# A change to a kernel

A Trainium2 kernel in raw Bass. Each change is traced through the code before it is run; then its result is given, and at the end why.

## The inputs

The reference program's inputs, by name, type and shape:

~~~text
L0_attn_x: float32 [8, 512, 256]
L0_attn_ln_gamma: float32 [256]
L0_attn_ln_beta: float32 [256]
L0_attn_W_in: float32 [1024, 256]
L0_attn_conv_w: float32 [512, 1, 4]
L0_attn_conv_b: float32 [512]
L0_attn_W_out: float32 [256, 512]
L0_attn_A: float32 [16, 16]
L0_attn_Bm: float32 [16, 512]
L0_attn_Cm: float32 [16, 512]
L0_ffn_w1: float32 [8, 256, 1024]
L0_ffn_b1: float32 [8, 1024]
L0_ffn_w2: float32 [8, 1024, 256]
L0_ffn_b2: float32 [8, 256]
L0_ffn_wr: float32 [256, 8]
L0_ffn_br: float32 [8]
L0_c: float32 [8, 256]
L0_wmod: float32 [256, 1536]
~~~

## The kernel

This version passes the check below. Parts that the changes do not touch are left out, as marked.

~~~python
from contextlib import ExitStack
import concourse.bass as bass
from concourse import mybir
F32 = mybir.dt.float32
BF16 = mybir.dt.bfloat16
I32 = mybir.dt.int32
ALU = mybir.AluOpType
ACT = mybir.ActivationFunctionType
AX = mybir.AxisListType
P = 128
EPS = 1e-5
class Step:
    TURN = 1
    def __init__(self, turns, plus):
        self.turns, self.plus = turns, plus
        self.place = plus % self.TURN
        self.turn = turns + plus // self.TURN if plus >= self.TURN else turns
        self.n = turns * self.TURN + plus
    def __add__(self, k):
        return type(self)(self.turns, self.plus + k)
class Batch(Step):
    TURN = 2
class Tile(Step):
    TURN = 4
def bcast(ap, axis, n):
    ap = ap.unsqueeze(axis)
    shape = list(ap.shape)
    shape[axis] = n
    return ap.to_broadcast(shape)
def adaln_mamba_moe(nc, x, gamma, beta, W_in, W_inT, conv_w, conv_b, W_outT, A, AT, BmT, Cm,
                    w1, b1, w2, b2, wr, br, cT, wmod, out):
    B, L, D = x.shape
    T = B * L
    DI = W_outT.shape[0]
    NS = A.shape[0]
    E, _, FF = w1.shape
    KD = D // P
    KC = DI // P
    KF = FF // P
    JT = L // P
    NT = T // P
    CH = P // NS
    NC = L // CH
    LEVELS = NC.bit_length() - 1
    TAPS = conv_w.shape[2]
    SLOTS = (T - E) // P + E
    NM = wmod.shape[1] // D
    GB = (NM - 1) * D
    WE = KD * FF
    FAR = 2 * T
    table = nc.dram_tensor("token_rows", [T, 3 * D], F32).ap()
    mod_dram = nc.dram_tensor("mod_rows", [B, NM * D], F32).ap()
    gb_dram = nc.dram_tensor("gb_rows", [B, D], F32).ap()
    bias_dram = nc.dram_tensor("bias_parts", [3, E * (FF + D)], BF16).ap()
    ctx = ExitStack()
    with ctx:
        def sb(name, shape, dt=F32):
            return ctx.enter_context(nc.sbuf_tensor(name, shape, dt))
        def sem(name):
            return ctx.enter_context(nc.semaphore(name))
# ... lines 61 to 63 left out
        w_out = proj[:, 2048:3072].rearrange("p (k n) -> p k n", k=KC)
# ... lines 65 to 67 left out
        mod_post = mods[:, 1024:2560].rearrange("p (b v d) -> p b v d", b=2, v=3)
        h_sb = mods[:, 2560:3584].rearrange("p (j d) -> p j d", j=JT)
        xn_sb = mods[:, 3584:4608].rearrange("p (j d) -> p j d", j=JT)
        xh = sb("xh", [P, 2, JT, D])
        trans = sb("trans", [P, 2 * KD * L])
        xnT = trans[:, 0:1024].rearrange("p (k t) -> p k t", k=KD)
        h2T = trans[:, 1024:2048].rearrange("p (k t) -> p k t", k=KD)
        y_sb = sb("y_sb", [P, KC, L])
        rec = sb("rec", [P, JT, 2 * D])
        g_in = sb("g_in", [P, KD, NS])
        own_row = sb("own_row", [P, CH])
        ident = sb("ident", [P, P])
# ... lines 80 to 84 left out
        gb_col = cols[:, 0:4].rearrange("p (v k) -> p v k", v=2)
# ... lines 86 to 90 left out
        stat = sb("stat", [P, 2, JT, 6])
        stat_c = sb("stat_c", [P, JT, 6])
        mr = sb("mr", [P, 3, 2, JT])
        tmp = sb("tmp", [P, 4, JT])
        const4 = sb("const4", [P, 5, JT])
        half4, inv4, quart4, eps4, mhalf4 = (const4[:, i, :] for i in range(5))
        lt_tok = sb("lt_tok", [P, P], BF16)
        lt_et = sb("lt_et", [P, 2, 2 * P], BF16)
        ones_bf = sb("ones_bf", [P, P], BF16)
# ... lines 100 to 107 left out
        v_sb = experts[0:NS, E - 1, DI:DI + L]
# ... lines 109 to 115 left out
        NB = E * (FF + D) // P
# ... lines 117 to 143 left out
        bias = proj[0:3, :].bitcast(BF16)
# ... lines 145 to 151 left out
        banks = [ctx.enter_context(nc.psum_tensor(f"bank{i}", [P, 512], F32)) for i in range(8)]
        ROT, ROTN = 2, 4
        OUT0 = 6
        rot = [banks[ROT + i][:, :] for i in range(ROTN)]
        state_ps = banks[1]
        ld_w, ld_small, ld_wmod = sem("ld_w"), sem("ld_small"), sem("ld_wmod")
        ld_x = [sem(f"ld_x{i}") for i in range(2)]
# ... lines 159 to 165 left out
        stats_x, stats_h, stats_p = sem("stats_x"), sem("stats_h"), sem("stats_p")
        norm_x, norm_h, norm_p = sem("norm_x"), sem("norm_h"), sem("norm_p")
        h_done, xn_done, xh_done = sem("h_done"), sem("xn_done"), sem("xh_done")
        xn_trans, xnT_done = sem("xn_trans"), sem("xnT_done")
        v_ps, v_done, loc_ps = sem("v_ps"), sem("v_done"), sem("loc_ps")
# ... lines 171 to 174 left out
        so_ps, t_done, y_done = sem("so_ps"), sem("t_done"), sem("y_done")
        op_ps, op_read, x1_done, h2_done = sem("op_ps"), sem("op_read"), sem("x1_done"), sem("h2_done")
        h2_trans, h2T_done, lg_ps, lg_done = (sem("h2_trans"), sem("h2T_done"), sem("lg_ps"),
                                              sem("lg_done"))
# ... lines 179 to 186 left out
        def batches(eng, step):
            step(Batch(0, 0), first=True, last=False)
            with eng.Fori(0, B // 2 - 1) as r:
                step(Batch(r, 1), first=False, last=False)
                step(Batch(r, 2), first=False, last=False)
            step(Batch(B // 2 - 1, 1), first=False, last=True)
        def tiles(eng, step):
            turns = (SLOTS - 1) // Tile.TURN
            with eng.Fori(0, turns) as r:
                for p in range(1, Tile.TURN + 1):
                    step(Tile(r, 0) + p)
            for k in range(turns * Tile.TURN + 1, SLOTS):
                step(Tile(0, 0) + k)
        def is_last(k):
            return isinstance(k.n, int) and k.n == SLOTS - 1
        FIRST_TILE, LAST_TILE = Tile(0, 0), Tile(0, 0) + (SLOTS - 1)
        def hold(eng, s, value):
            eng.wait_ge(s, value)
            eng.sem_inc(held, 1)
        AHEAD = 1
        def start_ahead(eng, *sems):
            for s in sems:
                eng.sem_inc(s, AHEAD)
        MOD_READY = 15
        BIAS_READY = 20
        POWERS_READY = 35
        N_CONST = 23
        NORM = 10
        HOT_READY, DIFF_READY, CNTB_READY, LO_READY, INDEX_READY = 5, 8, 11, 32, 40
        SCAN = LEVELS + 4
        block = ctx.enter_context(nc.Block())
        @block.sync
        def _(sp):
            x_v = x.rearrange("b (j p) d -> b p j d", p=P)
            start_ahead(sp, st_rec)
            def load_in(b):
                sp.dma_start(x_sb[:, b.place], x_v[b.n]).then_inc(ld_x[b.place], 16)
            def load_mod_in(b):
                sp.dma_start(mod_in[:, b.place].rearrange("p v d -> p (v d)"),
                             mod_dram[b.n, 0:2 * D].partition_broadcast(P)).then_inc(ld_x[b.place], 16)
            def load_mod_post(b):
                sp.dma_start(mod_post[:, b.place].rearrange("p v d -> p (v d)"),
                             mod_dram[b.n, 2 * D:GB].partition_broadcast(P)).then_inc(ld_mp[b.place], 16)
            def store_rows(b):
                sp.wait_ge(h2_done, 2 * JT * b.n + 2 * JT)
                sp.dma_start(table.rearrange("(b j p) n -> b p j n", p=P, j=JT)[b.n, :, :, 0:2 * D],
                             rec[:, :, :]).then_inc(st_rec, 16)
# ... lines 234 to 267 left out
            def step(i, first, last):
                if first:
                    return
                if not last:
                    sp.wait_ge(xh_done, 2 * i.n)
                    load_in(i + 1)
                    load_mod_in(i + 1)
                store_rows(i + -1)
                if not last:
                    load_mod_post(i + 1)
            batches(sp, step)
            store_rows(Batch(B // 2 - 1, 1))
            sp.wait_ge(y_done, KC * B)
            sp.wait_ge(so_ps, KC * B)
            for e in (E - 2, E - 1):
                sp.dma_start(experts[:, e, 0:WE].rearrange("p (k n) -> p k n", k=KD),
                             w1[e].rearrange("(k p) n -> p k n", p=P)).then_inc(ld_ex[e], 16)
                sp.dma_start(experts[:, e, WE:].rearrange("p (k n) -> p k n", k=KF),
                             w2[e].rearrange("(k p) n -> p k n", p=P)).then_inc(ld_ex[e], 16)
            sp.wait_ge(op_ps, JT * B)
            sp.wait_ge(st_bias, 16)
            sp.dma_start(bias[:, 0:E * (FF + D)], bias_dram).then_inc(ld_bias, 16)
        @block.scalar
        def _(act):
            start_ahead(act, hid_done, hidT_a)
            for e in range(E - 2):
                act.dma_start(experts[:, e, 0:WE].rearrange("p (k n) -> p k n", k=KD),
                              w1[e].rearrange("(k p) n -> p k n", p=P)).then_inc(ld_ex[e], 16)
                act.dma_start(experts[:, e, WE:].rearrange("p (k n) -> p k n", k=KF),
                              w2[e].rearrange("(k p) n -> p k n", p=P)).then_inc(ld_ex[e], 16)
            act.wait_ge(ld_wmod, 32)
            act.activation(silc[:, 1], silc[:, 0], ACT.Sigmoid).then_inc(su_a, 1)
            act.wait_ge(ld_small, 16 * 12)
            def trans_out(b):
                for k in range(KD):
                    act.wait_ge(xn_trans, KD * b.n + k + 1)
                    act.activation(xnT[:, k, :], banks[k][:, :], ACT.Identity, bias=gb_col[:, 1, k:k + 1],
                                   scale=gb_col[:, 0, k:k + 1]).then_inc(xnT_done, 1)
            def v_out(b):
                act.wait_ge(v_ps, b.n + 1)
                act.activation(v_sb, banks[0][0:NS, :], ACT.Copy).then_inc(v_done, 1)
            def h2_out(b):
                for k in range(KD):
                    act.wait_ge(h2_trans, AHEAD + KD * b.n + k + 1)
                    act.activation(h2T[:, k, :], banks[k][:, :], ACT.Copy).then_inc(h2T_done, 1)
            def step(i, first, last):
                trans_out(i)
                v_out(i)
                for j in range(KC):
                    if not first:
                        act.wait_ge(y_done, KC * (i + -1).n + j + 1)
                    act.wait_ge(xz_ps, 2 * KC * i.n + j + 1)
                    act.activation(zg[:, j, :], rot[j], ACT.Sigmoid).then_inc(zg_done, 1)
                for j in range(KC):
                    act.wait_ge(xz_ps, 2 * KC * i.n + KC + j + 1)
                    act.activation(conv[:, j, :], rot[j], ACT.Identity, bias=cb[:, j:j + 1],
                                   scale=cw[:, j, TAPS - 1:TAPS]).then_inc(tap0_done, 1)
                for j in range(KC):
                    act.wait_ge(conv_done, 3 * KC * i.n + 3 * j + 3)
                    act.activation(conv[:, j, :], conv[:, j, :], ACT.Silu).then_inc(silu_done, 1)
                if not first:
                    h2_out(i + -1)
            batches(act, step)
            h2_out(Batch(B // 2 - 1, 1))
            act.wait_ge(ro_d, DIFF_READY)
            act.activation(r_gate, r_dif, ACT.Sigmoid).then_inc(ro_a, 1)
            def gelu(k):
                for h in range(2):
                    if not k is FIRST_TILE:
                        act.wait_ge(t2_ps, AHEAD + 2 * (k + -1).n)
                    act.wait_ge(f1_ps, 2 * k.n + h + 1)
                    act.activation(hid[:, k.place % 2, 512 * h:512 * h + 512], banks[1 + 2 * (k.place % 2) + h][:, :],
                                   ACT.Gelu).then_inc(hid_done, 1)
            def hidT_low(k):
                act.wait_ge(t2_ps, AHEAD + 2 * k.n + 1)
                act.activation(hidT[:, 0:4, :].rearrange("p i t -> p (i t)"), banks[5][:, :],
                               ACT.Copy).then_inc(hidT_a, 1)
            gelu(FIRST_TILE)
            def tile(k):
                hidT_low(k + -1)
                gelu(k)
# ... lines 349 to 351 left out
        def _(pool):
            made = [0]
            def const(ins):
                made[0] += 1
                ins.then_inc(cst, 1)
                pool.wait_ge(cst, made[0])
# ... lines 358 to 360 left out
                                     base=-NS * (CH - 1), pattern=[[NS, CH]], channel_multiplier=1))
            const(pool.affine_select(out=own_row[:, :], in_=own_row[:, :], compare_op=ALU.is_ge, fill=0.0,
                                     base=NS * CH - 1, pattern=[[-NS, CH]], channel_multiplier=-1))
            for i, v in enumerate((0.5, 1.0 / D, 0.25, EPS, -0.5)):
                const(pool.memset(const4[:, i, :], v))
            const(pool.memset(ident[:, :], 0.0))
            const(pool.affine_select(out=ident[:, :], in_=ident[:, :], compare_op=ALU.not_equal, fill=1.0,
# ... lines 368 to 381 left out
                                allow_small_or_imprecise_dtypes=True))
            const(pool.memset(r_e[:, 0, E:E + 1], float(T)))
            assert made[0] == N_CONST
            def norm(b, st, out, ready, sem):
                me, qe, mo, qo = (st[:, :, c] for c in (1, 2, 4, 5))
                s, d, q, v = (tmp[:, c, :] for c in range(4))
                steps = [0]
                def op(o, a, b_, f):
                    steps[0] += 1
                    pool.tensor_tensor(o, a, b_, f).then_inc(sem, 1)
                def so_far():
                    pool.wait_ge(sem, NORM * b.n + steps[0])
                pool.wait_ge(ready, JT * b.n + JT)
                op(s, me, mo, ALU.add)
                op(d, me, mo, ALU.subtract)
                op(q, qe, qo, ALU.add)
                so_far()
                op(out[:, 0, :], s, half4, ALU.mult)
                op(d, d, d, ALU.mult)
                op(q, q, inv4, ALU.mult)
                so_far()
                op(d, d, quart4, ALU.mult)
                op(q, q, eps4, ALU.add)
                so_far()
                op(v, d, q, ALU.add)
                so_far()
                op(out[:, 1, :], v, mhalf4, ALU.pow)
                so_far()
                assert steps[0] == NORM
            def norms_in(b):
                norm(b, stat[:, 0], mr[:, 0], stats_x, norm_x)
                norm(b, stat[:, 1], mr[:, 1], stats_h, norm_h)
            def residual(b, first):
                pool.wait_ge(ld_mp[b.place], 16 * (b.turn + 1))
                pool.wait_ge(h_done, 2 * JT * b.n + 2 * JT)
                if not first:
                    pool.wait_ge(x1_done, (b + -1).n)
                pool.tensor_tensor(xh[:, b.place], h_sb, bcast(mod_post[:, b.place, 0, :], 1, JT),
                                   ALU.mult).then_inc(xh_done, 1)
                pool.wait_ge(xh_done, 2 * b.n + 1)
                pool.tensor_tensor(xh[:, b.place], xh[:, b.place], x_sb[:, b.place],
                                   ALU.add).then_inc(xh_done, 1)
            norms_in(Batch(0, 0))
            residual(Batch(0, 0), True)
            def step(i, first, last):
                if not last:
                    norms_in(i + 1)
                if not first:
                    norm(i + -1, stat_c, mr[:, 2], stats_p, norm_p)
                pool.wait_ge(op_ps, JT * i.n)
                for j in range(KC):
                    pool.wait_ge(zg_done, KC * i.n + j + 1)
                    pool.wait_ge(t_done, KC * i.n + j + 1)
                    pool.tensor_tensor(y_sb[:, j, :], conv[:, j, :], zg[:, j, :],
                                       ALU.mult).then_inc(y_done, 1)
                if not last:
                    residual(i + 1, first)
            batches(pool, step)
            norm(Batch(B // 2 - 1, 1), stat_c, mr[:, 2], stats_p, norm_p)
            pool.wait_ge(st_rec, AHEAD + 16 * B)
            pool.wait_ge(st_mod, 16 * (2 + B))
            pool.wait_ge(ro_d, INDEX_READY)
            def gather(k):
                pool.tensor_copy(idx_k[:, k.place, :],
                                 idx_i[:, :, bass.ds(k.n, 1)].rearrange("p v o -> p (v o)")).then_inc(idx_done, 1)
                hold(pool, idx_done, k.n + 1)
                pool.indirect_dma_start(
                    out=rows[:, k.place, :], out_offset=None, in_=table,
                    in_offset=bass.IndirectOffsetOnAxis(ap=idx_k[:, k.place, 0:1], axis=0)).then_inc(got[k.place], 16)
            def scatter(k):
                hold(pool, res_done, AHEAD + k.n + 1)
                pool.indirect_dma_start(
                    out=out.rearrange("b l d -> (b l) d"),
                    out_offset=bass.IndirectOffsetOnAxis(ap=idx_k[:, k.place, 1:2], axis=0),
                    in_=res[:, k.place, :], in_offset=None,
                    bounds_check=T - 1, oob_is_err=False).then_inc(put[k.place], 16)
            def turn(k):
                scatter(k)
                hold(pool, put[k.place], 16 * (k.turn + 1))
                gather(k + Tile.TURN)
# ... lines 462 to 474 left out
        def _(dve):
            chained = [0]
            def link(ins, s=su_d):
                chained[0] += 1
                ins.then_inc(s, 1)
                dve.wait_ge(s, chained[0])
# ... lines 481 to 517 left out
            def stats_in(b):
                dve.wait_ge(ld_x[b.place], 32 * (b.turn + 1))
                for j in range(JT):
                    dve.bn_stats(stat[:, 0, j, :], x_sb[:, b.place, j, :]).then_inc(stats_x, 1)
            def modulate(b):
                dve.wait_ge(xh_done, 2 * b.n)
                dve.wait_ge(norm_x, NORM * (b.n + 1))
                for j in range(JT):
                    dve.scalar_tensor_tensor(h_sb[:, j, :], x_sb[:, b.place, j, :], mr[:, 0, 0, j:j + 1],
                                             mod_in[:, b.place, 1, :], ALU.subtract, ALU.mult).then_inc(h_done, 1)
                for j in range(JT):
                    dve.wait_ge(h_done, 2 * JT * b.n + j + 1)
                    dve.scalar_tensor_tensor(h_sb[:, j, :], h_sb[:, j, :], mr[:, 0, 1, j:j + 1],
                                             mod_in[:, b.place, 0, :], ALU.mult, ALU.add).then_inc(h_done, 1)
                for j in range(JT):
                    dve.wait_ge(h_done, 2 * JT * b.n + JT + j + 1)
                    dve.bn_stats(stat[:, 1, j, :], h_sb[:, j, :]).then_inc(stats_h, 1)
            def normalize(b):
                dve.wait_ge(xn_trans, KD * b.n)
                dve.wait_ge(norm_h, NORM * (b.n + 1))
                for j in range(JT):
                    dve.tensor_scalar(xn_sb[:, j, :], h_sb[:, j, :], mr[:, 1, 0, j:j + 1],
                                      mr[:, 1, 1, j:j + 1], ALU.subtract, ALU.mult).then_inc(xn_done, 1)
            def taps(i, j):
                dve.wait_ge(tap0_done, KC * i.n + j + 1)
                for d in range(1, TAPS):
                    if d > 1:
                        dve.wait_ge(conv_done, 3 * KC * i.n + 3 * j + d - 1)
                    dve.scalar_tensor_tensor(conv[:, j, d:], rot[j][:, 0:L - d],
                                             cw[:, j, TAPS - 1 - d:TAPS - d], conv[:, j, d:],
                                             ALU.mult, ALU.add).then_inc(conv_done, 1)
            def chunk_states(i):
                dve.wait_ge(so_ps, KC * i.n)
                dve.wait_ge(loc_ps, i.n + 1)
                dve.tensor_copy(l_state[:, :], state_ps[:, 0:NC]).then_inc(scan_done, 1)
                dve.tensor_copy(e_state[:, :], state_ps[0:NS, 0:NC]).then_inc(scan_done, 1)
            def double(i, lv):
                m = 1 << lv
                dve.wait_ge(scan_ps, (LEVELS + 1) * i.n + lv + 1)
                dve.tensor_tensor(e_state[:, m:], e_state[:, m:], state_ps[0:NS, NC:2 * NC - m],
                                  ALU.add).then_inc(scan_done, 1)
            def all_states(i):
                dve.wait_ge(scan_ps, (LEVELS + 1) * (i.n + 1))
                dve.tensor_tensor(l_state[:, 1:], l_state[:, 1:], state_ps[:, 2 * NC:3 * NC - 1],
                                  ALU.add).then_inc(scan_done, 1)
                dve.wait_ge(scan_done, SCAN * i.n + LEVELS + 3)
                dve.tensor_tensor(spread.rearrange("p (c t) -> p c t", t=CH), bcast(l_state[:, :], 2, CH),
                                  bcast(own_row[:, :], 1, NC), ALU.mult).then_inc(scan_done, 1)
            def add_states(i, j):
                dve.wait_ge(silu_done, KC * i.n + j + 1)
                dve.wait_ge(so_ps, KC * i.n + j + 1)
                dve.tensor_tensor(conv[:, j, :], conv[:, j, :], rot[j], ALU.add).then_inc(t_done, 1)
            def residual_out(b):
                dve.wait_ge(st_rec, AHEAD + 16 * b.n)
                dve.wait_ge(h2_trans, AHEAD + KD * b.n)
                for j in range(JT):
                    dve.wait_ge(op_ps, JT * b.n + j + 1)
                    dve.tensor_tensor(rec[:, j, D:], banks[OUT0 + j % 2][:, 0:D], mod_post[:, b.place, 0, :],
                                      ALU.mult).then_inc(op_read, 1)
                dve.wait_ge(xh_done, 2 * b.n + 2)
                dve.wait_ge(op_read, JT * b.n + JT)
                dve.tensor_tensor(rec[:, :, D:], rec[:, :, D:], xh[:, b.place], ALU.add).then_inc(x1_done, 1)
                dve.wait_ge(x1_done, b.n + 1)
                for j in range(JT):
                    dve.bn_stats(stat_c[:, j, :], rec[:, j, D:]).then_inc(stats_p, 1)
            def modulate_out(b):
                dve.wait_ge(norm_p, NORM * (b.n + 1))
                for j in range(JT):
                    dve.scalar_tensor_tensor(rec[:, j, 0:D], rec[:, j, D:], mr[:, 2, 0, j:j + 1],
                                             mod_post[:, b.place, 2, :], ALU.subtract, ALU.mult).then_inc(h2_done, 1)
                for j in range(JT):
                    dve.wait_ge(h2_done, 2 * JT * b.n + j + 1)
                    dve.scalar_tensor_tensor(rec[:, j, 0:D], rec[:, j, 0:D], mr[:, 2, 1, j:j + 1],
                                             mod_post[:, b.place, 1, :], ALU.mult, ALU.add).then_inc(h2_done, 1)
            def keep_logits(b):
                dve.wait_ge(lg_ps, b.n + 1)
                dve.tensor_tensor(logits[:, bass.ds(b.n * JT, JT), :],
                                  banks[OUT0][:, 0:JT * E].rearrange("p (j e) -> p j e", j=JT),
                                  bcast(br_sb[:, :], 1, JT), ALU.add).then_inc(lg_done, 1)
            stats_in(Batch(0, 0))
            modulate(Batch(0, 0))
            normalize(Batch(0, 0))
            dve.wait_ge(st_bias, 16)
            def step(i, first, last):
                chunk_states(i)
                if not last:
                    stats_in(i + 1)
                double(i, 0)
                if not last:
                    modulate(i + 1)
                double(i, 1)
                taps(i, 0)
                double(i, 2)
                taps(i, 1)
                double(i, 3)
                if not last:
                    normalize(i + 1)
                double(i, 4)
                taps(i, 2)
                double(i, 5)
                taps(i, 3)
                all_states(i)
                if not first:
                    residual_out(i + -1)
                add_states(i, 0)
                add_states(i, 1)
                if not first:
                    modulate_out(i + -1)
                add_states(i, 2)
                add_states(i, 3)
                if not first:
                    keep_logits(i + -1)
            batches(dve, step)
# ... lines 631 to 634 left out
            def route(ins):
                link(ins, ro_d)
# ... lines 637 to 696 left out
            def hT_out(k):
                dve.wait_ge(t1_ps, k.n + 1)
                dve.tensor_copy(hT[:, k.place % 2].rearrange("p k t -> p (k t)"), banks[0][:, 0:D]).then_inc(hT_done, 1)
            def hidT_high(k):
                dve.wait_ge(t2_ps, AHEAD + 2 * k.n + 2)
                dve.tensor_copy(hidT[:, 4:8, :].rearrange("p i t -> p (i t)"), banks[6][:, :]).then_inc(hidT_d, 1)
            def finish(k):
                dve.wait_ge(f2_ps, k.n + 1)
                dve.scalar_tensor_tensor(res[:, k.place, :], banks[7][:, 0:D], inv[:, 1, bass.ds(k.n, 1)],
                                         rows[:, k.place, 2 * D:], ALU.mult, ALU.mult).then_inc(gated, 1)
                dve.wait_ge(gated, AHEAD + k.n + 1)
                dve.tensor_tensor(res[:, k.place, :], res[:, k.place, :], rows[:, k.place, D:2 * D],
                                  ALU.add).then_inc(res_done, 1)
            hT_out(FIRST_TILE)
            hT_out(FIRST_TILE + 1)
            def tile(k):
                hidT_high(k + -1)
                if not is_last(k):
                    hT_out(k + 1)
                finish(k + -1)
# ... lines 717 to 720 left out
        def _(pe):
# ... lines 722 to 741 left out
            for lv in range(1, LEVELS):
                pe.wait_ge(su_d, BIAS_READY + CH + 1 + lv)
                pe.matmul(banks[4][0:NS, 0:NS], dbl[:, lv - 1, 1], dbl[:, lv - 1, 0], start=True, stop=True)
                pe.matmul(banks[4][0:NS, NS:2 * NS], dbl[:, lv - 1, 0], dbl[:, lv - 1, 1],
                          start=True, stop=True).then_inc(su_p, 1)
            pe.wait_ge(su_d, POWERS_READY)
            pe.wait_ge(ld_w, 32)
            pe.wait_ge(ld_cm, 16 * CH)
            pe.wait_ge(cst, N_CONST)
            def xn_transpose(b):
                for k in range(KD):
                    for j in range(JT):
                        if k == 0:
                            pe.wait_ge(xn_done, JT * b.n + j + 1)
                        tr = pe.transpose(banks[k][:, j * P:(j + 1) * P], xn_sb[:, j, k * P:(k + 1) * P], ident[:, :])
                    tr.then_inc(xn_trans, 1)
            def state_inputs(b):
                pe.wait_ge(xnT_done, KD * (b.n + 1))
                for k in range(KD):
                    mm = pe.matmul(banks[0][0:NS, :], g_in[:, k, :], xnT[:, k, :], start=(k == 0), stop=(k == KD - 1))
                mm.then_inc(v_ps, 1)
            def local_states(b):
                pe.wait_ge(v_done, b.n + 1)
                for s in range(CH):
                    mm = pe.matmul(state_ps[:, 0:NC], powers[:, 0, (s + 1) * NS:(s + 1) * NS + P], v_sb[:, s::CH],
                                   start=(s == 0), stop=(s == CH - 1))
                mm.then_inc(loc_ps, 1)
            def project(b, j, is_x):
                c = j * P + (0 if is_x else DI)
                for k in range(KD):
                    mm = pe.matmul(rot[j], w_in[:, k, c:c + P], xnT[:, k, :], start=(k == 0), stop=(k == KD - 1))
                mm.then_inc(xz_ps, 1)
            def double(i, lv):
                m = 1 << lv
                hold(pe, scan_done, SCAN * i.n + 2 + lv)
                pe.matmul(state_ps[0:NS, NC:2 * NC - m], dbl[:, lv, 0], e_state[:, 0:NC - m],
                          start=True, stop=True).then_inc(scan_ps, 1)
            def carry_states(i):
                pe.wait_ge(scan_done, SCAN * i.n + 2 + LEVELS)
                pe.matmul(state_ps[:, 2 * NC:3 * NC - 1], powers[:, 0, 0:CH * NS], e_state[:, 0:NC - 1],
                          start=True, stop=True).then_inc(scan_ps, 1)
            def state_out(i, j):
                if j == 0:
                    pe.wait_ge(scan_done, SCAN * (i.n + 1))
                pe.wait_ge(conv_done, 3 * KC * i.n + 3 * j + 3)
                pe.matmul(rot[j], cm_t[:, j * P:(j + 1) * P], spread, start=True, stop=True).then_inc(so_ps, 1)
            def project_out(b, j):
                if j == 0:
                    pe.wait_ge(y_done, KC * (b.n + 1))
                    pe.wait_ge(lg_done, AHEAD + b.n)
                if j >= 2:
                    pe.wait_ge(op_read, JT * b.n + j - 1)
                for k in range(KC):
                    mm = pe.matmul(banks[OUT0 + j % 2][:, 0:D], y_sb[:, k, j * P:(j + 1) * P], w_out[:, k, :],
                                   start=(k == 0), stop=(k == KC - 1))
                mm.then_inc(op_ps, 1)
            def router(b):
                pe.wait_ge(h2_done, 2 * JT * (b.n + 1))
                for k in range(KD):
                    for j in range(JT):
                        tr = pe.transpose(banks[k][:, j * P:(j + 1) * P], rec[:, j, k * P:(k + 1) * P], ident[:, :])
                    tr.then_inc(h2_trans, 1)
                pe.wait_ge(h2T_done, KD * (b.n + 1))
                for j in range(JT):
                    for k in range(KD):
                        mm = pe.matmul(banks[OUT0][:, j * E:(j + 1) * E], h2T[:, k, j * P:(j + 1) * P], wr_sb[:, k, :],
                                       start=(k == 0), stop=(k == KD - 1))
                mm.then_inc(lg_ps, 1)
            def step(i, first, last):
                xn_transpose(i)
                state_inputs(i)
                for j in range(KC):
                    if not first:
                        pe.wait_ge(t_done, KC * (i + -1).n + j + 1)
                    project(i, j, False)
                    if j == 0:
                        local_states(i)
                    if j == 1:
                        double(i, 0)
                double(i, 1)
                for j in range(KC):
                    pe.wait_ge(zg_done, KC * i.n + j + 1)
                    project(i, j, True)
                    if j >= 1:
                        double(i, j + 1)
                for j in range(JT):
                    if not first:
                        project_out(i + -1, j)
                    if j == 1:
                        double(i, 5)
                        carry_states(i)
                for j in range(KC):
                    state_out(i, j)
                if not first:
                    router(i + -1)
            batches(pe, step)
            for j in range(JT):
                project_out(Batch(B // 2 - 1, 1), j)
            router(Batch(B // 2 - 1, 1))
            pe.wait_ge(ro_d, HOT_READY)
            for c in range(2):
                mm = pe.matmul(banks[2][:, c:c + 1], onehot[:, c * P:(c + 1) * P], ones_bf[:, 0:1], start=True, stop=True)
            mm.then_inc(ro_p, 1)
            pe.wait_ge(ro_d, CNTB_READY)
            for c in range(2):
# ... lines 847 to 862 left out
            def expert(k):
                return pe.value_load(ek[0:1, bass.ds(k.n, 1)], min_val=0, max_val=E - 1)
            def turn_in(k):
                if k is not FIRST_TILE:
                    pe.wait_ge(hT_done, k.n)
                pe.wait_ge(got[k.place], 16 * (k.turn + 1))
                for c in range(KD):
                    tr = pe.transpose(banks[0][:, c * P:(c + 1) * P], rows[:, k.place, c * P:(c + 1) * P], ident[:, :])
                tr.then_inc(t1_ps, 1)
# ... lines 872 to 885 left out
            def turn_hidden(k):
                hold(pe, hid_done, AHEAD + 2 * (k.n + 1))
                for i in range(KF):
                    if i % 4 == 0:
                        pe.wait_ge(hidT_a if i == 0 else hidT_d, AHEAD + k.n)
                    tr = pe.transpose(banks[5 + i // 4][:, (i % 4) * P:(i % 4 + 1) * P],
                                      hid[:, k.place % 2, i * P:(i + 1) * P], ident[:, :])
                    if i % 4 == 3:
                        tr.then_inc(t2_ps, 1)
            def down(k):
                e = expert(k)
                hold(pe, gated, AHEAD + k.n)
                hold(pe, hidT_d, AHEAD + k.n + 1)
                pe.wait_ge(hidT_a, AHEAD + k.n + 1)
                w = experts[:, bass.ds(e, 1), :].rearrange("p o n -> p (o n)")
                bw = bias2[:, bass.ds(e, 1), :].rearrange("p o n -> p (o n)")
                for i in range(KF):
                    pe.matmul(banks[7][:, 0:D], hidT[:, i, :], w[:, WE + i * D:WE + (i + 1) * D],
                              start=(i == 0), stop=False)
                pe.matmul(banks[7][:, 0:D], ones_bf[0:3, :], bw, start=False, stop=True).then_inc(f2_ps, 1)
# ... lines 906 to 908 left out
            def tile(k):
                turn_hidden(k + -1)
                if not is_last(k):
                    turn_in(k + 1)
                up(k)
                down(k + -1)
# ... lines 915 to 917 left out
_INS = ['x', 'ln_gamma', 'ln_beta', 'W_in', 'W_inT', 'conv_w', 'conv_b', 'W_outT', 'A', 'AT', 'BmT', 'Cm',
        'w1', 'b1', 'w2', 'b2', 'wr', 'br', 'cT', 'wmod']
_OUTS = [((8, 512, 256), 'float32')]
def kernel(**inputs):
# ... lines 922 to 934 left out
    for name in _INS:
        a = _np.ascontiguousarray(given[name])
        arrays[f"in_{name}_dram"] = a
        args.append(nc.dram_tensor(f"in_{name}_dram", a.shape, _mybir.dt.from_np(a.dtype), kind="ExternalInput").ap())
    for i, (shape, dtype) in enumerate(_OUTS):
        dt = _mybir.dt.from_np(_np.dtype(dtype))
        args.append(nc.dram_tensor(f"out_{i}_dram", shape, dt, kind="ExternalOutput").ap())
# ... lines 942 to 945 left out
~~~

## The check

Each version is built for the chip and then run in the instruction-level simulator with its race detector on. The run must end, and the outputs must be finite and agree with the reference within bounds. A version can fail by a data race, a semaphore race, a deadlock, NaN or inf, wrong values, a read of memory that it has not written, or a refusal by the build. The simulator fills memory that was never written with NaN and refuses most reads of bytes that still belong to an earlier tile.

## Change 1, to the kernel above

~~~diff
--- before.py
+++ after.py
@@ -91,9 +91,10 @@
         stat = sb("stat", [P, 2, JT, 6])
         stat_c = sb("stat_c", [P, JT, 6])
         mr = sb("mr", [P, 3, 2, JT])
+        shift_h = sb("shift_h", [P, 2, JT])
         tmp = sb("tmp", [P, 4, JT])
-        const4 = sb("const4", [P, 5, JT])
-        half4, inv4, quart4, eps4, mhalf4 = (const4[:, i, :] for i in range(5))
+        const4 = sb("const4", [P, 6, JT])
+        half4, inv4, quart4, eps4, mhalf4, zero4 = (const4[:, i, :] for i in range(6))
         lt_tok = sb("lt_tok", [P, P], BF16)
         lt_et = sb("lt_et", [P, 2, 2 * P], BF16)
         ones_bf = sb("ones_bf", [P, P], BF16)
@@ -152,6 +153,7 @@
         banks = [ctx.enter_context(nc.psum_tensor(f"bank{i}", [P, 512], F32)) for i in range(8)]
         ROT, ROTN = 2, 4
         OUT0 = 6
+        XN = (0, 7)
         rot = [banks[ROT + i][:, :] for i in range(ROTN)]
         state_ps = banks[1]
         ld_w, ld_small, ld_wmod = sem("ld_w"), sem("ld_small"), sem("ld_wmod")
@@ -210,8 +212,9 @@
         MOD_READY = 15
         BIAS_READY = 20
         POWERS_READY = 35
-        N_CONST = 23
+        N_CONST = 24
         NORM = 10
+        NORM_H = NORM + 2
         HOT_READY, DIFF_READY, CNTB_READY, LO_READY, INDEX_READY = 5, 8, 11, 32, 40
         SCAN = LEVELS + 4
         block = ctx.enter_context(nc.Block())
@@ -284,7 +287,7 @@
                              w1[e].rearrange("(k p) n -> p k n", p=P)).then_inc(ld_ex[e], 16)
                 sp.dma_start(experts[:, e, WE:].rearrange("p (k n) -> p k n", k=KF),
                              w2[e].rearrange("(k p) n -> p k n", p=P)).then_inc(ld_ex[e], 16)
-            sp.wait_ge(op_ps, JT * B)
+            sp.wait_ge(op_ps, 2 * B)
             sp.wait_ge(st_bias, 16)
             sp.dma_start(bias[:, 0:E * (FF + D)], bias_dram).then_inc(ld_bias, 16)
         @block.scalar
@@ -301,17 +304,25 @@
             def trans_out(b):
                 for k in range(KD):
                     act.wait_ge(xn_trans, KD * b.n + k + 1)
-                    act.activation(xnT[:, k, :], banks[k][:, :], ACT.Identity, bias=gb_col[:, 1, k:k + 1],
+                    act.activation(xnT[:, k, :], banks[XN[k]][:, :], ACT.Identity, bias=gb_col[:, 1, k:k + 1],
                                    scale=gb_col[:, 0, k:k + 1]).then_inc(xnT_done, 1)
             def v_out(b):
                 act.wait_ge(v_ps, b.n + 1)
-                act.activation(v_sb, banks[0][0:NS, :], ACT.Copy).then_inc(v_done, 1)
+                act.activation(v_sb, banks[XN[1]][0:NS, :], ACT.Copy).then_inc(v_done, 1)
             def h2_out(b):
                 for k in range(KD):
                     act.wait_ge(h2_trans, AHEAD + KD * b.n + k + 1)
                     act.activation(h2T[:, k, :], banks[k][:, :], ACT.Copy).then_inc(h2T_done, 1)
+            def normalize(b, first):
+                if not first:
+                    act.wait_ge(xn_trans, KD * b.n)
+                act.wait_ge(norm_h, NORM_H * (b.n + 1))
+                for j in range(JT):
+                    act.activation(xn_sb[:, j, :], h_sb[:, j, :], ACT.Identity, bias=shift_h[:, 1, j:j + 1],
+                                   scale=mr[:, 1, 1, j:j + 1]).then_inc(xn_done, 1)
+            normalize(Batch(0, 0), True)
+            trans_out(Batch(0, 0))
             def step(i, first, last):
-                trans_out(i)
                 v_out(i)
                 for j in range(KC):
                     if not first:
@@ -322,9 +333,13 @@
                     act.wait_ge(xz_ps, 2 * KC * i.n + KC + j + 1)
                     act.activation(conv[:, j, :], rot[j], ACT.Identity, bias=cb[:, j:j + 1],
                                    scale=cw[:, j, TAPS - 1:TAPS]).then_inc(tap0_done, 1)
+                if not last:
+                    normalize(i + 1, False)
                 for j in range(KC):
                     act.wait_ge(conv_done, 3 * KC * i.n + 3 * j + 3)
                     act.activation(conv[:, j, :], conv[:, j, :], ACT.Silu).then_inc(silu_done, 1)
+                if not last:
+                    trans_out(i + 1)
                 if not first:
                     h2_out(i + -1)
             batches(act, step)
@@ -361,7 +376,7 @@
                                      base=-NS * (CH - 1), pattern=[[NS, CH]], channel_multiplier=1))
             const(pool.affine_select(out=own_row[:, :], in_=own_row[:, :], compare_op=ALU.is_ge, fill=0.0,
                                      base=NS * CH - 1, pattern=[[-NS, CH]], channel_multiplier=-1))
-            for i, v in enumerate((0.5, 1.0 / D, 0.25, EPS, -0.5)):
+            for i, v in enumerate((0.5, 1.0 / D, 0.25, EPS, -0.5, 0.0)):
                 const(pool.memset(const4[:, i, :], v))
             const(pool.memset(ident[:, :], 0.0))
             const(pool.affine_select(out=ident[:, :], in_=ident[:, :], compare_op=ALU.not_equal, fill=1.0,
@@ -382,7 +397,7 @@
                                 allow_small_or_imprecise_dtypes=True))
             const(pool.memset(r_e[:, 0, E:E + 1], float(T)))
             assert made[0] == N_CONST
-            def norm(b, st, out, ready, sem):
+            def norm(b, st, out, ready, sem, total=NORM):
                 me, qe, mo, qo = (st[:, :, c] for c in (1, 2, 4, 5))
                 s, d, q, v = (tmp[:, c, :] for c in range(4))
                 steps = [0]
@@ -390,7 +405,7 @@
                     steps[0] += 1
                     pool.tensor_tensor(o, a, b_, f).then_inc(sem, 1)
                 def so_far():
-                    pool.wait_ge(sem, NORM * b.n + steps[0])
+                    pool.wait_ge(sem, total * b.n + steps[0])
                 pool.wait_ge(ready, JT * b.n + JT)
                 op(s, me, mo, ALU.add)
                 op(d, me, mo, ALU.subtract)
@@ -407,10 +422,15 @@
                 so_far()
                 op(out[:, 1, :], v, mhalf4, ALU.pow)
                 so_far()
-                assert steps[0] == NORM
+                if total == NORM_H:
+                    op(shift_h[:, 0, :], out[:, 0, :], out[:, 1, :], ALU.mult)
+                    so_far()
+                    op(shift_h[:, 1, :], zero4, shift_h[:, 0, :], ALU.subtract)
+                    so_far()
+                assert steps[0] == total
             def norms_in(b):
                 norm(b, stat[:, 0], mr[:, 0], stats_x, norm_x)
-                norm(b, stat[:, 1], mr[:, 1], stats_h, norm_h)
+                norm(b, stat[:, 1], mr[:, 1], stats_h, norm_h, NORM_H)
             def residual(b, first):
                 pool.wait_ge(ld_mp[b.place], 16 * (b.turn + 1))
                 pool.wait_ge(h_done, 2 * JT * b.n + 2 * JT)
@@ -428,14 +448,15 @@
                     norms_in(i + 1)
                 if not first:
                     norm(i + -1, stat_c, mr[:, 2], stats_p, norm_p)
-                pool.wait_ge(op_ps, JT * i.n)
+                if not last:
+                    residual(i + 1, first)
+                if not first:
+                    pool.wait_ge(op_ps, 2 * i.n)
                 for j in range(KC):
                     pool.wait_ge(zg_done, KC * i.n + j + 1)
                     pool.wait_ge(t_done, KC * i.n + j + 1)
                     pool.tensor_tensor(y_sb[:, j, :], conv[:, j, :], zg[:, j, :],
                                        ALU.mult).then_inc(y_done, 1)
-                if not last:
-                    residual(i + 1, first)
             batches(pool, step)
             norm(Batch(B // 2 - 1, 1), stat_c, mr[:, 2], stats_p, norm_p)
             pool.wait_ge(st_rec, AHEAD + 16 * B)
@@ -521,6 +542,7 @@
                     dve.bn_stats(stat[:, 0, j, :], x_sb[:, b.place, j, :]).then_inc(stats_x, 1)
             def modulate(b):
                 dve.wait_ge(xh_done, 2 * b.n)
+                dve.wait_ge(xn_done, JT * b.n)
                 dve.wait_ge(norm_x, NORM * (b.n + 1))
                 for j in range(JT):
                     dve.scalar_tensor_tensor(h_sb[:, j, :], x_sb[:, b.place, j, :], mr[:, 0, 0, j:j + 1],
@@ -532,12 +554,6 @@
                 for j in range(JT):
                     dve.wait_ge(h_done, 2 * JT * b.n + JT + j + 1)
                     dve.bn_stats(stat[:, 1, j, :], h_sb[:, j, :]).then_inc(stats_h, 1)
-            def normalize(b):
-                dve.wait_ge(xn_trans, KD * b.n)
-                dve.wait_ge(norm_h, NORM * (b.n + 1))
-                for j in range(JT):
-                    dve.tensor_scalar(xn_sb[:, j, :], h_sb[:, j, :], mr[:, 1, 0, j:j + 1],
-                                      mr[:, 1, 1, j:j + 1], ALU.subtract, ALU.mult).then_inc(xn_done, 1)
             def taps(i, j):
                 dve.wait_ge(tap0_done, KC * i.n + j + 1)
                 for d in range(1, TAPS):
@@ -570,12 +586,12 @@
             def residual_out(b):
                 dve.wait_ge(st_rec, AHEAD + 16 * b.n)
                 dve.wait_ge(h2_trans, AHEAD + KD * b.n)
-                for j in range(JT):
-                    dve.wait_ge(op_ps, JT * b.n + j + 1)
-                    dve.tensor_tensor(rec[:, j, D:], banks[OUT0 + j % 2][:, 0:D], mod_post[:, b.place, 0, :],
-                                      ALU.mult).then_inc(op_read, 1)
+                for h in range(2):
+                    dve.wait_ge(op_ps, 2 * b.n + h + 1)
+                    dve.tensor_tensor(rec[:, 2 * h:2 * h + 2, D:], banks[OUT0 + h][:, :].rearrange("p (j d) -> p j d", j=2),
+                                      bcast(mod_post[:, b.place, 0, :], 1, 2), ALU.mult).then_inc(op_read, 1)
                 dve.wait_ge(xh_done, 2 * b.n + 2)
-                dve.wait_ge(op_read, JT * b.n + JT)
+                dve.wait_ge(op_read, 2 * b.n + 2)
                 dve.tensor_tensor(rec[:, :, D:], rec[:, :, D:], xh[:, b.place], ALU.add).then_inc(x1_done, 1)
                 dve.wait_ge(x1_done, b.n + 1)
                 for j in range(JT):
@@ -596,7 +612,6 @@
                                   bcast(br_sb[:, :], 1, JT), ALU.add).then_inc(lg_done, 1)
             stats_in(Batch(0, 0))
             modulate(Batch(0, 0))
-            normalize(Batch(0, 0))
             dve.wait_ge(st_bias, 16)
             def step(i, first, last):
                 chunk_states(i)
@@ -606,25 +621,21 @@
                 if not last:
                     modulate(i + 1)
                 double(i, 1)
+                if not first:
+                    residual_out(i + -1)
                 taps(i, 0)
                 double(i, 2)
                 taps(i, 1)
                 double(i, 3)
-                if not last:
-                    normalize(i + 1)
+                taps(i, 2)
                 double(i, 4)
-                taps(i, 2)
+                taps(i, 3)
                 double(i, 5)
-                taps(i, 3)
                 all_states(i)
                 if not first:
-                    residual_out(i + -1)
-                add_states(i, 0)
-                add_states(i, 1)
-                if not first:
                     modulate_out(i + -1)
-                add_states(i, 2)
-                add_states(i, 3)
+                for j in range(KC):
+                    add_states(i, j)
                 if not first:
                     keep_logits(i + -1)
             batches(dve, step)
@@ -748,17 +759,18 @@
             pe.wait_ge(ld_w, 32)
             pe.wait_ge(ld_cm, 16 * CH)
             pe.wait_ge(cst, N_CONST)
-            def xn_transpose(b):
-                for k in range(KD):
+            def xn_transpose(b, k, first):
+                    if k == 1 and not first:
+                        pe.wait_ge(op_read, 2 * (b + -1).n)
                     for j in range(JT):
                         if k == 0:
                             pe.wait_ge(xn_done, JT * b.n + j + 1)
-                        tr = pe.transpose(banks[k][:, j * P:(j + 1) * P], xn_sb[:, j, k * P:(k + 1) * P], ident[:, :])
+                        tr = pe.transpose(banks[XN[k]][:, j * P:(j + 1) * P], xn_sb[:, j, k * P:(k + 1) * P], ident[:, :])
                     tr.then_inc(xn_trans, 1)
             def state_inputs(b):
                 pe.wait_ge(xnT_done, KD * (b.n + 1))
                 for k in range(KD):
-                    mm = pe.matmul(banks[0][0:NS, :], g_in[:, k, :], xnT[:, k, :], start=(k == 0), stop=(k == KD - 1))
+                    mm = pe.matmul(banks[XN[1]][0:NS, :], g_in[:, k, :], xnT[:, k, :], start=(k == 0), stop=(k == KD - 1))
                 mm.then_inc(v_ps, 1)
             def local_states(b):
                 pe.wait_ge(v_done, b.n + 1)
@@ -785,31 +797,32 @@
                     pe.wait_ge(scan_done, SCAN * (i.n + 1))
                 pe.wait_ge(conv_done, 3 * KC * i.n + 3 * j + 3)
                 pe.matmul(rot[j], cm_t[:, j * P:(j + 1) * P], spread, start=True, stop=True).then_inc(so_ps, 1)
-            def project_out(b, j):
-                if j == 0:
-                    pe.wait_ge(y_done, KC * (b.n + 1))
-                    pe.wait_ge(lg_done, AHEAD + b.n)
-                if j >= 2:
-                    pe.wait_ge(op_read, JT * b.n + j - 1)
-                for k in range(KC):
-                    mm = pe.matmul(banks[OUT0 + j % 2][:, 0:D], y_sb[:, k, j * P:(j + 1) * P], w_out[:, k, :],
-                                   start=(k == 0), stop=(k == KC - 1))
-                mm.then_inc(op_ps, 1)
-            def router(b):
+            def project_out(b):
+                pe.wait_ge(y_done, KC * (b.n + 1))
+                pe.wait_ge(lg_done, AHEAD + b.n)
+                for j in range(JT):
+                    for k in range(KC):
+                        mm = pe.matmul(banks[OUT0 + j // 2][:, (j % 2) * D:(j % 2 + 1) * D],
+                                       y_sb[:, k, j * P:(j + 1) * P], w_out[:, k, :], start=(k == 0), stop=(k == KC - 1))
+                    if j % 2 == 1:
+                        mm.then_inc(op_ps, 1)
+            def h2_transpose(b):
                 pe.wait_ge(h2_done, 2 * JT * (b.n + 1))
                 for k in range(KD):
                     for j in range(JT):
                         tr = pe.transpose(banks[k][:, j * P:(j + 1) * P], rec[:, j, k * P:(k + 1) * P], ident[:, :])
                     tr.then_inc(h2_trans, 1)
+            def router(b):
                 pe.wait_ge(h2T_done, KD * (b.n + 1))
                 for j in range(JT):
                     for k in range(KD):
                         mm = pe.matmul(banks[OUT0][:, j * E:(j + 1) * E], h2T[:, k, j * P:(j + 1) * P], wr_sb[:, k, :],
                                        start=(k == 0), stop=(k == KD - 1))
                 mm.then_inc(lg_ps, 1)
+            for k in range(KD):
+                xn_transpose(Batch(0, 0), k, True)
+            state_inputs(Batch(0, 0))
             def step(i, first, last):
-                xn_transpose(i)
-                state_inputs(i)
                 for j in range(KC):
                     if not first:
                         pe.wait_ge(t_done, KC * (i + -1).n + j + 1)
@@ -819,24 +832,29 @@
                     if j == 1:
                         double(i, 0)
                 double(i, 1)
+                if not first:
+                    project_out(i + -1)
                 for j in range(KC):
                     pe.wait_ge(zg_done, KC * i.n + j + 1)
                     project(i, j, True)
                     if j >= 1:
                         double(i, j + 1)
-                for j in range(JT):
-                    if not first:
-                        project_out(i + -1, j)
-                    if j == 1:
-                        double(i, 5)
-                        carry_states(i)
+                if not last:
+                    xn_transpose(i + 1, 0, first)
+                double(i, 5)
+                if not last:
+                    xn_transpose(i + 1, 1, first)
+                carry_states(i)
                 for j in range(KC):
                     state_out(i, j)
+                if not last:
+                    state_inputs(i + 1)
                 if not first:
+                    h2_transpose(i + -1)
                     router(i + -1)
             batches(pe, step)
-            for j in range(JT):
-                project_out(Batch(B // 2 - 1, 1), j)
+            project_out(Batch(B // 2 - 1, 1))
+            h2_transpose(Batch(B // 2 - 1, 1))
             router(Batch(B // 2 - 1, 1))
             pe.wait_ge(ro_d, HOT_READY)
             for c in range(2):
~~~

### Trace

1. The diff, in order.
- SBUF: new `shift_h` [P,2,JT]; `const4` grows to 6 rows with `zero4`.
- `XN = (0, 7)` names the banks for the xn transposes.
- `N_CONST` 24; `NORM_H` 12.
- SP: final wait `op_ps` 2*B.
- ACT: `trans_out` uses `banks[XN[k]]`, `v_out` uses bank 7. `normalize` arrives from DVE. Normalize and `trans_out` for batch i+1 run in step i.
- Pool: one more memset, two more ops in the h norm, `residual(i + 1)` ahead of the y products, `op_ps` wait 2*i.
- DVE: `modulate` waits `xn_done`; `normalize` goes; `residual_out` reads two whole banks and moves after `double(i, 1)`; `modulate_out` goes before all `add_states`.
- PE: split `xn_transpose`, `project_out` with two row groups per bank, `h2_transpose` split from `router`, new order.

2. Sizes from x (8,512,256): B=8, D=256, JT=4, KD=2. P/NS and LEVELS: doubles 0 to 5 give LEVELS=6, NC=64, CH=8, NS=16, SCAN=10. KC=4, since `y_sb` and rot use four places.

3. Constants. The memset tuple goes from 5 to 6 values, so 23+1=24 matches the assert. The norm ops number 3+3+2+1+1=10, plus two is 12, matching `assert steps[0] == total`. `so_far` uses `total * b.n`, so batch 1 of norm_h starts at 12. Each new op is followed by a wait before its result is read. Growth is 32+16=48 bytes per partition; the full total cannot be formed from the printed lines.

4. Is the arithmetic of `normalize` right? `shift_h[:, 1]` = 0 - mean*rstd, and Identity with scale rstd gives h*rstd - mean*rstd. The Trainium skill gives func(scale*in+bias) with per-partition pointers. That equals the removed subtract and multiply.

5. Who protects the statistics now that DVE's `norm_h` wait is gone? DVE `modulate(b)` rewrites h_sb and stat[:,1] after `xn_done` 4*b. ACT raised that count in normalize(b-1), after `norm_h` 12*b, so Pool has read stat[:,1] and ACT has read h_sb. Pool rewrites mr[:,1] and shift_h for b only after `stats_h` 4b+4, downstream of the same wait. For b=0 the waits are zero; for b=1, 4; for b=7, 28, which normalize(6) in ACT step 5 supplies. Closed. Pool's residual read of h_sb is still covered by `xh_done` 2*b.

6. xn_sb and xnT. normalize(i+1) waits `xn_trans` 2*(i+1), reached by both transposes of batch i in PE step i-1 (or the prologue). trans_out(i+1) overwrites xnT; its `xn_trans` counts come from transposes placed after every `project(i, j, True)`, and the Trainium skill states that matmuls complete in program order. Reads of xnT are finished.

7. Bank 7. xn_transpose(i+1,1) waits `op_read` 2*i. residual_out(i-1) makes the total 2*i exactly: at i=1, 2; at i=6, 12. In step 0 the bank was last read by v_out(0), and local_states(0) waited `v_done` 1. state_inputs(i+1) waits `xnT_done` 2*(i+2), so ACT has left bank 7. project_out(i) in step i+1 follows local_states(i+1), whose `v_done` wait covers v_out's read. What setup does with bank 7 is in left-out lines; PE's `su_d` wait precedes the first transpose.

8. Bank 0 and bank 1. xn_transpose(i+1,0) fills bank 0; the earlier reader h2_out(i-2) was awaited by router(i-2) through `h2T_done`. h2_transpose(i-1) writes bank 0 after state_inputs(i+1) has awaited trans_out. Last step: no xn, nothing outstanding. For bank 1, h2_transpose(i-1) follows `scan_done` 10*(i+1), so DVE's last state_ps read is over. local_states(i+1) follows router(i-1), which awaited h2_out's read of bank 1.

9. Does the second group in a bank harm the first? For j=0, columns 0:256 complete with k=0..3; j=1 then starts in 256:512. The PSUM rule says the start clears bits of the whole bank, not data, and group 0 takes no more matmuls. Both are finished when `op_ps` rises at j=1 and j=3. The DVE reads bank 6 at 2b+1 and bank 7 at 2b+2, shapes [P,2,256] on all operands. One PSUM input, one SBUF input: legal.

10. Banks 6 reuse: project_out(i-1) waits `lg_done` i, which keep_logits(i-2) in DVE step i-1 supplies with AHEAD. router(i-1) overwrites bank 6 only after `h2_done`, behind residual_out. The single `op_read` wait for j>=2 is no longer needed, since each bank is filled once per batch.

11. y_sb. Pool writes y(i) after `op_ps` 2*i, that is after project_out(i-1). That call sits in PE step i before the True projections and needs `y_done` 4*i, from Pool step i-1. SP's final 2*B=16 equals eight batches of two.

12. Can step i cycle? PE: False projects, local, double 0 and 1, project_out(i-1), True projects with doubles 2,3,4, xn 0, double 5, xn 1, carry. DVE: double 1, residual_out(i-1) (needs that project_out), taps 0, double 2, taps 1, double 3, taps 2, double 4, taps 3, double 5. PE double 3 needs DVE double 2, behind taps 0, whose projection is already issued. PE double 4 needs DVE double 3, behind taps 1, issued. xn 0 needs ACT normalize(i+1), after four tap0s (all projections issued) and Pool norms_in(i+1), fed by DVE modulate(i+1) before double 1. Double 5 needs taps 2, available. No cycle.

13. End of step. modulate_out(i-1) needs norm_p, which Pool computes after norms_in(i+1) and before residual. Silu needs only taps; trans_out(i+1) follows silu; state_inputs waits for it while the DVE's `so_ps` values are already issued. h2_transpose comes next, then ACT h2_out. No cycle.

14. Does the earlier residual(i+1) block? It needs `ld_mp`, loaded by SP after store_rows(i-1), which needs `h2_done` from modulate_out(i-1); this precedes add_states and needs no y of step i. `x1_done` i comes from residual_out(i-1), which also frees xh of that place. For i=0 the x1 wait is skipped and the store plays no part. SP's prologue is left out, but its `ld_mp` use is unchanged. The load over mod_post follows `h2_done`, whose chain includes the old `xh_done`.

15. rec is written earlier in step i. `st_rec` AHEAD+16*(i-1) and `h2_trans` AHEAD+2*(i-1) both come from step i-1. stat_c and mr[:,2] keep DVE order plus `stats_p`. h2T is rewritten only after `h2_trans`, behind router(i-2).

16. Tail and prologue. After the loop, project_out(7), h2_transpose(7) and router(7) run in the needed order. The DVE tail calls are in left-out lines. ACT's normalize(0) waits on Pool and DVE, neither of which needs ACT beyond `su_a`, already raised on the printed lines.

17. No printed line yields a fault. The riskiest new access is the batch i+1 transpose into bank 7, shared with project_out and v; `pe.wait_ge(op_read, 2 * (b + -1).n)` and the `v_done` wait close it. Remaining doubt lies in left-out setup uses of bank 7 and in 48 bytes of space. The forecast is a pass.

Verdict before the run: it passes the check (chance of passing: 88 in 100).

### Result

The version passed the check.

## Why change 1 passed

A near version deadlocked:

~~~text
DeadlockException: Deadlock detected!
simulate(): machine quiescent with 9 timeline(s) still parked — deadlock:
  The program has branches, so an instruction said to be still to come may never run.
  Core 0: SP is stuck at I-179 (EventSemaphore, just before kernel.py:292): op_ps (Sem148) is 16 and must be >= 32. Everything found on this core that adds to it has run; PE I-2844 (Matmult, kernel.py:805) is the last in program order.
  Core 0: DVE is stuck at I-2114 (TensorCopy, kernel.py:710): t1_ps (Sem169) is 0 and must be >= 1. PE I-2918 (Matmult, kernel.py:888) would add 1, but comes 2 instructions after I-2916, where PE is stuck; 6 more instructions would add to it.
[cut]
~~~

From that version to this one:

~~~diff
--- before.py
+++ after.py
@@ -288,5 +288,5 @@
                 sp.dma_start(experts[:, e, WE:].rearrange("p (k n) -> p k n", k=KF),
                              w2[e].rearrange("(k p) n -> p k n", p=P)).then_inc(ld_ex[e], 16)
-            sp.wait_ge(op_ps, JT * B)
+            sp.wait_ge(op_ps, 2 * B)
             sp.wait_ge(st_bias, 16)
             sp.dma_start(bias[:, 0:E * (FF + D)], bias_dram).then_inc(ld_bias, 16)
~~~

The change makes `project_out` raise `op_ps` only under `if j % 2 == 1`, so twice per batch where the starting kernel raised it four times. Over B = 8 batches the total is 16. Every absolute wait on that semaphore had to shrink with it:
- Pool: `pool.wait_ge(op_ps, 2 * i.n)`
- DVE: `dve.wait_ge(op_ps, 2 * b.n + h + 1)`
- SP, after its loop: `sp.wait_ge(op_ps, 2 * B)`

The last is the easy one to miss, because it stands outside the batch step.

The near version kept `sp.wait_ge(op_ps, JT * B)`, which asks for 32. The message says exactly this: `op_ps` is 16, must be >= 32, and every add found has run. SP then never issues the `bias` load behind that wait. PE is reported stuck at I-2916, so `t1_ps` stays 0 and DVE waits. That PE waits for `ld_bias` is likely, since its wait is in left-out or cut lines. In the starting kernel four increments per batch gave 32, so the same SP line was right.

The deciding rule comes from the code and the message: a wait must not exceed the sum of increments. The new order also holds in the printed lines: bank 7 is guarded by `pe.wait_ge(op_read, 2 * (b + -1).n)` and by the `v_done` wait.

The trace in hindsight. Step 11 decided it: "SP's final 2*B=16 equals eight batches of two", which is the near version's failing count. Steps 7 and 12 support it with the bank 7 waits and the order of doubles, taps and transposes. Steps 7, 14 and 16 lean partly on left-out lines (setup uses of bank 7, SP's prologue, the DVE tail), and step 3 leaves the space total open. The pass settles those doubts for the check; a run on the chip is not run. Step 17 named the bank 7 transpose as the riskiest access, whereas the near version broke at the SP wait.

To carry over. When a change makes a producer increment a semaphore fewer times per batch, recount every wait on it on every engine, including those outside the loop, against the total over all batches.
